# A change to a kernel

A Trainium2 kernel in raw Bass. Each change is traced through the code before it is run; then its result is given, and at the end why.

## The inputs

From the reference program:

~~~python
kernel_name = 'mk_seq_postln_d1_jaxref_r4_386a6e'
_drawn_inputs = setup_inputs
def setup_inputs(seed: int=0):
    np.random.seed(seed)
    _w = jnp.asarray
    def _L0_attn_setup():
        import jax, jax.numpy as jnp
        import numpy as np
        B, N, D = (2, 1024, 512)
        H, DH, W = (8, 128, 128)
        SCALE = 8.0
        def _l2norm(t):
            return t / jnp.maximum(jnp.linalg.norm(t, axis=-1, keepdims=True), 1e-12)
        key = jax.random.key(seed)
        ks = jax.random.split(key, 5)
        return {'x': jax.random.normal(ks[0], (B, N, D), jnp.float32), 'Wq': jax.random.normal(ks[1], (H * DH, D), jnp.float32) * 0.02, 'Wkv': jax.random.normal(ks[2], (2 * H * DH, D), jnp.float32) * 0.02, 'q_scale': jnp.ones((DH,), jnp.float32), 'k_scale': jnp.ones((DH,), jnp.float32), 'Wg': jax.random.normal(ks[3], (H, D), jnp.float32) * 0.02, 'bg': jnp.zeros((H,), jnp.float32), 'Wo': jax.random.normal(ks[4], (D, H * DH), jnp.float32) * 0.02}
    _L0_attn_in = _L0_attn_setup()
    def _L0_ffn_setup():
        import jax, jax.numpy as jnp
        import numpy as np
        B, S, DIM = (2, 512, 512)
        INTER = 256
        E = 8
        K = 2
        N_SHARED = 1
        ROUTE_SCALE = 1.0
        key = jax.random.key(seed)
        ks = jax.random.split(key, 8)
        s_in = 1.0 / np.sqrt(DIM)
        s_hid = 1.0 / np.sqrt(INTER)
        return {'x': jax.random.normal(ks[0], (B, S, DIM), dtype=jnp.float32), 'gate_w': jax.random.normal(ks[1], (E, DIM), dtype=jnp.float32) * s_in, 'w1': jax.random.normal(ks[2], (E, INTER, DIM), dtype=jnp.float32) * s_in, 'w2': jax.random.normal(ks[3], (E, DIM, INTER), dtype=jnp.float32) * s_hid, 'w3': jax.random.normal(ks[4], (E, INTER, DIM), dtype=jnp.float32) * s_in, 'ws1': jax.random.normal(ks[5], (N_SHARED * INTER, DIM), dtype=jnp.float32) * s_in, 'ws2': jax.random.normal(ks[6], (DIM, N_SHARED * INTER), dtype=jnp.float32) * s_hid, 'ws3': jax.random.normal(ks[7], (N_SHARED * INTER, DIM), dtype=jnp.float32) * s_in}
    _L0_ffn_in = _L0_ffn_setup()
    _d = {'L0_attn_x': _L0_attn_in['x'], 'L0_attn_Wq': _L0_attn_in['Wq'], 'L0_attn_Wkv': _L0_attn_in['Wkv'], 'L0_attn_q_scale': _L0_attn_in['q_scale'], 'L0_attn_k_scale': _L0_attn_in['k_scale'], 'L0_attn_Wg': _L0_attn_in['Wg'], 'L0_attn_bg': _L0_attn_in['bg'], 'L0_attn_Wo': _L0_attn_in['Wo'], 'L0_ffn_gate_w': _L0_ffn_in['gate_w'], 'L0_ffn_w1': _L0_ffn_in['w1'], 'L0_ffn_w2': _L0_ffn_in['w2'], 'L0_ffn_w3': _L0_ffn_in['w3'], 'L0_ffn_ws1': _L0_ffn_in['ws1'], 'L0_ffn_ws2': _L0_ffn_in['ws2'], 'L0_ffn_ws3': _L0_ffn_in['ws3']}
    _x0 = _d['L0_attn_x']
    _d['L0_attn_x'] = jax.random.normal(jax.random.fold_in(jax.random.key(seed), 1), (4, 1024, 512), dtype=_x0.dtype)
    del _x0
    return _d
def setup_inputs(seed=0):
    import zlib
    import numpy as np
    out = dict(_drawn_inputs(seed))
    spreads = {'L0_attn_q_scale': (1.0, 0.6), 'L0_attn_k_scale': (1.0, 0.6), 'L0_attn_bg': (0.0, 0.8)}
    factors = {'L0_attn_Wq': 2.705, 'L0_attn_Wg': 5.837}
    for name, (base, spread) in spreads.items():
        noise = np.random.default_rng([zlib.crc32(name.encode()), seed]).standard_normal(out[name].shape)
        drawn = base * np.exp(spread * noise) if base else spread * noise
        out[name] = jnp.asarray(drawn.astype(out[name].dtype))
    for name, factor in factors.items():
        out[name] = (out[name] * factor).astype(out[name].dtype)
    return out
~~~

## The kernel

This version passes the check below. Parts that the changes do not touch are left out, as marked.

~~~python
from contextlib import ExitStack
import concourse.bass as bass
from concourse import mybir
ALU = mybir.AluOpType
ACT = mybir.ActivationFunctionType
F32 = mybir.dt.float32
F32R = mybir.dt.float32r
BF16 = mybir.dt.bfloat16
U32 = mybir.dt.uint32
I32 = mybir.dt.int32
AX_X = mybir.AxisListType.X
P = 128
D = 512
DC = D // P
H = 8
T = 4096
NT = T // P
BLOCKS = 8
E = 8
I = 256
IC = I // P
EPS = 1e-5
BIG = 1e38
GRP = 512
HPG = GRP // P
# ... lines 26 to 32 stand in the diff
NQ = NX + NT
NCOL = 3 * H * P + H + E
DG = D + E
NSC = 2 * NT
RS = 24
# ... lines 38 to 44 stand in the diff
            return ctx.enter_context(nc.semaphore(name))
        def sbuf(stack, name, shape, dt=F32):
            return stack.enter_context(nc.sbuf_tensor(name, shape, dt))
        bank = [ctx.enter_context(nc.psum_tensor(f"bank{i}", [P, GRP], F32)) for i in range(8)]
        psA, psS, psT, psO, psY = bank[0:2], bank[2:4], bank[4:6], bank[6], bank[7]
# ... lines 50 to 131 left out
        sb = ExitStack()
        s3 = ExitStack()
        zs = sbuf(s3, "zs", [P, NT - S1, D])
# ... lines 135 to 142 left out
        sbuf(s1, "to_the_low_parts", [P, E, DC, GRP])
        w13_f = [sbuf(s1, f"w13_f{e}", [P, DC, GRP]) for e in range(E)]
        s1.close()
        w13h = sbuf(sb, "w13h", [P, E, DC, GRP], F32R)
        w13l = sbuf(sb, "w13l", [P, E, DC, GRP], F32R)
        slot_t = sbuf(sb, "slot_t", [P, 2 * P])
        sh13h = sbuf(sb, "sh13h", [P, DC, GRP], F32R)
        bx = sbuf(sb, "bx", [P, 4, D])
        bh = sbuf(sb, "bh", [P, 2, DC, P], F32R)
        bl = sbuf(sb, "bl", [P, 2, DC, P], F32R)
        gg = sbuf(sb, "gg", [P, 2, I])
        gTh = sbuf(sb, "gTh", [P, 2, IC, P], F32R)
        sh2h = sbuf(sb, "sh2h", [P, IC, GRP], F32R)
        eo = sbuf(sb, "eo", [P, 2, D])
        s2 = ExitStack()
        sh2_raw = sbuf(s2, "sh2_raw", [P, IC, GRP])
        s2.close()
        sh2l = sbuf(sb, "sh2l", [P, IC, GRP], F32R)
# ... lines 161 to 167 stand in the diff
        dst_u = sbuf(sb, "dst_u", [P, NX], U32)
        slot_f = sbuf(sb, "slot_f", [P, 2, NX])
        slot_w = sbuf(sb, "slot_w", [P, NX])
        expert_of = sbuf(sb, "expert_of", [P, NX], I32)
        ones_e = sbuf(sb, "ones_e", [P, E])
        jp = sbuf(sb, "jp", [P, E])
        small = sbuf(sb, "small", [P, 6, E])
        small_i = sbuf(sb, "small_i", [P, 2, E], I32)
        blk_f = sbuf(sb, "blk_f", [P, E])
        blk_u = sbuf(sb, "blk_u", [P, E], U32)
        idxc = sbuf(sb, "idxc", [P, E, 1], U32)
        dstc = sbuf(sb, "dstc", [P, E, 1], U32)
        sbuf(sb, "to_the_shared_low_part", [P, 3 * H * P // 2 - NX * (E + 7) - 14 * E])
        sh13l = sbuf(sb, "sh13l", [P, DC, GRP], F32R)
        gTl = sbuf(sb, "gTl", [P, 2, IC, P], F32R)
        sbuf(sb, "to_the_end_of_xr", [P, 2 * DG - 2 * IC * P])
        bx2 = sbuf(sb, "bx2", [P, 1, D])
        sb.close()
# ... lines 186 to 237 left out
        x2_out = [sem(f"x2_out{i}") for i in range(2)]
# ... lines 239 to 254 left out
        f_hi = sem("f_hi")
        f_lo = sem("f_lo")
# ... lines 257 to 267 left out
        dstc_s = sem("dstc_s")
        tx_s = sem("tx_s")
# ... lines 270 to 274 left out
        tg_s = sem("tg_s")
        gt_s = sem("gt_s")
# ... lines 277 to 284 stand in the diff
        gab_s = sem("gab_s")
        y_s = sem("y_s")
# ... lines 287 to 295 left out
        PROJ = ["q0", "k0", "q1", "k1", "v0", "v1", "v2"]
        QKV_COLS = {"q0": 0, "k0": H * P, "q1": GRP, "k1": H * P + GRP, "v0": 2 * H * P, "v1": 2 * H * P + GRP,
                    "v2": 2 * H * P + GRP + GRP // 2}
        QKV_WIDTH = {"v1": GRP // 2, "v2": GRP // 2 + H + E}
        PROJ_QK = ["q0", "k0", "q1", "k1"]
        W_LOADS = ["q0", "k0", "q1", "k1", "v0", "v1"]
# ... lines 302 to 304 left out
        def in_steps(eng, step):
            for s in range(3 * G):
                step(s, s % G, group=((s - 4) // G if s >= 4 else None))
            with eng.Fori(3, NG) as i:
                for j in range(G):
                    step(G * i + j, j, middle=True, group=i - 2)
        def routed(g, k):
            return 2 + RS * g + k
        def settled(eng):
            eng.sem_inc(turns[eng.engine], 1)
        def stages(s, middle):
            return (middle or s < NT), (middle or 1 <= s <= NT), (middle or s >= 2)
        def kind(q):
            return None if q < 0 or q >= NQ else "ex" if S1 <= q < S1 + NX else "sh"
        def row(q, q0):
            return q - S1 if kind(q0) == "ex" else q if q0 < S1 else q - NX
        def interior(q):
            return S1 + 4 <= q < S1 + NX - 4
# ... lines 323 to 329 stand in the diff
            b = place(q0)
            return bx[:, b, :] if b < 4 else bx2[:, b - 4, :]
        def landed(q, q0):
            if kind(q0) == "ex":
                return bxg_in[place(q0)], 4 * (row(q, q0) - q0 % 4) + 16
            return bx_in[place(q0)], 16 * (row(q, q0) // 5 + 1)
        def place_free(q, q0):
# ... lines 337 to 360 stand in the diff
        assert sorted(ORDER) == list(range(PAIRS))
        assert all(c < EARLY or at >= 2 * c + 2 - S1 for c, at in zip(ORDER, AT))
        AFTER = range(PAIRS, PAIRS + 2)
        def pair_at(q0):
            return AT.index(q0 - FIRST) if q0 - FIRST in AT else None
        def z_of(n):
            c = ORDER[n]
            return ga[:, n % 4, :, :] if c < EARLY else zs[:, 2 * c - S1:2 * c - S1 + 2, :]
# ... lines 369 to 371 left out
        def _(sp):
            sp.dma_start(xt[:, 0, :, :], xT[:, 0:P].rearrange("(c p) n -> p c n", p=P)).then_inc(xt_in[0], 16)
            for n in range(NW):
                if n >= 6:
                    sp.wait_ge(w_lo, n - 5)
                if n < 6:
                    c0 = [0, H * P, GRP, H * P + GRP, 2 * H * P, 2 * H * P + GRP][n]
# ... lines 379 to 382 left out
            def weights(e):
                src = w13T[e, :, :].rearrange("(c p) n -> p c n", p=P)
                sp.dma_start(w13_f[e][:, :, :], src).then_inc(w13_in[e], 16)
            def load(q, q0):
                sp.dma_start(rows_of(q0), x2_d[row(q, q0) * P:(row(q, q0) + 1) * P, :]).then_inc(bx_in[place(q0)], 16)
            def store_rows(w, par):
                sp.wait_ge(x2_s, w + 1)
                settled(sp)
                for dst in (x2_d, eo_d):
                    sp.dma_start(dst[bass.ds(w * P, P), :], xr[:, par, 0:D]).then_inc(x2_out[par], 16)
                sp.dma_start(eo_d[bass.ds(w * P + T, P), :], zero_d).then_inc(zero_out, 16)
            def step(s, j, middle=False, group=None):
                par = j % 2
                proj_on, attn_on, out_on = stages(s, middle)
                if middle or s + 1 < NT:
                    if middle or s >= 1:
                        sp.wait_ge(x_lo, s)
                        settled(sp)
                    sp.dma_start(xt[:, 1 - par, :, :],
                                 xT[:, bass.ds((s + 1) * P, P)].rearrange("(c p) n -> p c n", p=P))\
# ... lines 403 to 409 stand in the diff
                if middle or s >= 2:
                    sp.wait_ge(x2_out[par], 32 * (s // 2) if not middle else 16 * (s - par))
                    settled(sp)
                sp.dma_start(xr[:, par, 0:D], x[bass.ds(s * P, P), :]).then_inc(xr_in[par], 16)
                if not middle and s == 0:
                    sp.dma_start(wo_n[:, :, :], wo.rearrange("(c p) k -> p c k", p=P)).then_inc(wo_n_in, 16)
                if not middle and s == 1:
                    sp.wait_ge(kv_clear, 2)
                    sp.dma_start(zero_d.rearrange("p (h d) -> p h d", d=P), kTh[:, 1, 0:HPG, :].bitcast(F32)).then_inc(zero_in, 16)
                if not middle and s == 2:
                    sp.wait_ge(wog_s, 1)
                    sp.dma_start(sh_raw[:, :, :], w13T[E, :, :].rearrange("(c p) n -> p c n", p=P)).then_inc(sh_in, 16)
            in_steps(sp, step)
            sp.wait_ge(proj, 7 * NT)
            sp.wait_ge(x_lo, NT + 1)
            sp.wait_ge(ss_s, 4 * NT)
            for q in range(3):
                load(q, q)
            weights(0)
            sp.wait_ge(sim_s, 4 * NT)
            sp.dma_start(sh2_raw[:, :, :], w2T[E, :, :].rearrange("(c p) n -> p c n", p=P)).then_inc(sh2_in, 16)
# ... lines 431 to 436 stand in the diff
            def load_second(q, q0):
                b = q0 % 2
                if q0 >= S1 + 2:
                    sp.wait_ge(w2_lo, row(q, q0) - 1)
                    settled(sp)
                e = nc.values_load(expert_of[0:1, bass.ds(row(q, q0), 1)], engines=[mybir.EngineType.SP], min_val=0,
                                   max_val=E - 1, skip_runtime_bounds_check_because="it is a count cut off at E - 1")
                sp.dma_start(w2_raw[:, b, :, :],
                             w2T[bass.ds(e, 1), :, :].rearrange("a (c p) n -> p (a c) n", p=P)).then_inc(w2_in[b], 16)
            def load_pair(n):
# ... lines 447 to 449 left out
                for dst, src in ((ga, eo_d), (gb, eo_d[T:2 * T, :])):
                    sp.dma_start(dst[:, b, :, :],
# ... lines 452 to 463 left out
            def step(q, q0):
                par = q0 % 2
                if q0 + 1 == S1:
                    sp.wait_ge(experts_s, 1)
                if kind(q0 + 1) == "ex":
                    load_second(q + 1, q0 + 1)
                for k in ((5, 6) if q0 == 3 else (q0 + 3,)):
# ... lines 471 to 482 stand in the diff
                if pair_at(q0) is not None:
                    combine(pair_at(q0))
            tile_steps(sp, step)
            for n in AFTER:
                combine(n)
            for q in o_out:
                sp.wait_ge(q, 16 * NT // 2)
        @block.gpsimd
        def _(pool):
# ... lines 492 to 501 left out
            pool.memset(empty[:, :, 0], float(2 * T)).then_inc(tok0, 1)
# ... lines 503 to 511 left out
            pool.affine_select(out=ident[:, :], in_=ident[:, :], compare_op=ALU.not_equal, fill=1.0, base=0,
                               pattern=[[-1, P]], channel_multiplier=1).then_inc(consts, 1)
            pool.affine_select(out=mask[:, 1, :], in_=mask[:, 1, :], compare_op=ALU.is_ge, fill=BIG, base=0,
                               pattern=[[-1, P]], channel_multiplier=1).then_inc(consts, 1)
            pool.affine_select(out=mask[:, 0, :], in_=mask[:, 0, :], compare_op=ALU.is_ge, fill=BIG, base=0,
                               pattern=[[1, P]], channel_multiplier=-1).then_inc(consts, 1)
            for i in range(0, NT // 2, BLOCKS // 2):
                pool.memset(flag[:, i:i + 1], BIG).then_inc(consts, 1)
            def group_constants():
                pool.iota(rec[:, :, :, 0], pattern=[[P, G], [T, 2]], base=0, channel_multiplier=1,
                          allow_small_or_imprecise_dtypes=True).then_inc(rec_id, 1)
                pool.iota(rec_last[:, :, :, 0], pattern=[[P, G], [T, 2]], base=T - G * P, channel_multiplier=1,
# ... lines 524 to 526 left out
                pool.iota(rev[:, :], pattern=[[-1, E]], base=E, channel_multiplier=0,
                          allow_small_or_imprecise_dtypes=True).then_inc(route_const, 1)
                pool.iota(e_base[:, :], pattern=[[T, E]], base=0, channel_multiplier=0,
                          allow_small_or_imprecise_dtypes=True).then_inc(route_const, 1)
                pool.iota(carry[:, :], pattern=[[T, E]], base=0, channel_multiplier=0,
                          allow_small_or_imprecise_dtypes=True).then_inc(route_const, 1)
                pool.wait_ge(route_const, 6)
                pool.affine_select(out=tri[:, :], in_=tri[:, :], compare_op=ALU.is_ge, fill=0.0, base=-1,
                                   pattern=[[1, P]], channel_multiplier=-1).then_inc(route_const, 1)
            def table_constants():
                pool.wait_ge(wo_s, 2 * NT)
                pool.iota(jx[:, :, :], pattern=[[1, NX], [0, E]], base=0, channel_multiplier=0,
                          allow_small_or_imprecise_dtypes=True).then_inc(b_const, 1)
# ... lines 540 to 546 stand in the diff
            def scatter_records(g, tiles):
                last = isinstance(g, int) and g == NG - 1
                slots, records = (slot_last, rec_last) if last else (slot_u, rec)
# ... lines 550 to 553 left out
                for t in tiles:
                    for k in range(2):
                        pool.indirect_dma_start(out=slot_d,
                                                out_offset=bass.IndirectOffsetOnAxis(slots[:, k, t:t + 1], 0),
                                                in_=records[:, t, k, :], in_offset=None).then_inc(scat, 16)
            def next_ids(g):
                pool.wait_ge(scat, 32 * G * (g + 1))
                settled(pool)
                pool.tensor_scalar(rec[:, :, :, 0], rec[:, :, :, 0], float(G * P), None, ALU.add).then_inc(rec_id, 1)
# ... lines 563 to 576 left out
            def step(s, j, middle=False, group=None):
                par = j % 2
                proj_on, attn_on, out_on = stages(s, middle)
                power(4 * s, first=(not middle and s == 0))
                if out_on:
                    row_power(s - 2)
                power(4 * s + 1)
                if attn_on:
                    normalise(s - 1, 0)
                power(4 * s + 2)
                if attn_on:
                    normalise(s - 1, 1)
                power(4 * s + 3)
                if middle or s + 1 < NT:
                    split_x(s + 1, 1 - par, first=(not middle and s == 0))
                if not middle and s == 1:
                    group_constants()
                if j == 0 and middle:
                    next_ids(group - 1)
                if j == 1 and group is not None:
                    if not middle:
                        pool.wait_ge(tok_zero, 16)
                    scatter_records(group, range(G))
            in_steps(pool, step)
            pool.wait_ge(f_hi, 1)
# ... lines 602 to 604 left out
            normalise(NT - 1, 1)
            next_ids(NG - 3)
            row_power(NT - 1)
# ... lines 608 to 612 left out
            pool.indirect_dma_start(out=slot_t[0:NX, :], out_offset=None, in_=slot_d.rearrange("(r c) a -> r (c a)", c=P),
                                    in_offset=bass.IndirectOffsetOnAxis(blk_u[0:NX, 0:1], 0)).then_inc(tok_in, 16)
            def gather(q, q0):
# ... lines 616 to 618 left out
                pool.tensor_copy(idxc[:, b, :], idx_u[:, bass.ds(row(q, q0), 1)]).then_inc(idxc_s, 1)
                pool.wait_ge(idxc_s, row(q, q0) + 1)
                settled(pool)
# ... lines 622 to 642 stand in the diff
                pool.tensor_tensor(ga[:, b, :, :], ga[:, b, :, :], gb[:, b, :, :], ALU.add).then_inc(gab_s, 1)
            def pair_power(n):
                b = n % 2
# ... lines 646 to 648 left out
                pool.tensor_scalar(rs2[:, b, :], mv2[:, b, :, 1], EPS, None, ALU.add).then_inc(fve, 1)
# ... lines 650 to 654 left out
            def step(q, q0):
                if kind(q0 + 3) == "ex":
                    if q0 + 3 == S1:
                        pool.wait_ge(idx_s, 1)
# ... lines 659 to 664 stand in the diff
                    add_pair(0)
                if pair_at(q0) is not None:
                    n = pair_at(q0)
                    if n + 1 < PAIRS:
                        add_pair(n + 1)
                    pair_power(n)
            tile_steps(pool, step)
        @block.scalar
        def _(act):
# ... lines 674 to 678 left out
            def weight_high(n):
                act.wait_ge(w_in[n % 6], 16 * (n // 6 + 1))
                if n < 6:
                    c0 = QKV_COLS[W_LOADS[n]]
                    dst = wh[:, :, c0:c0 + GRP]
                else:
                    act.wait_ge(w_lo, 6)
                    dst = woh[:, (n - 6) * HPG:(n - 5) * HPG, 0:D]
                act.activation(dst, stage[n % 6], ACT.Copy).then_inc(w_hi, 1)
# ... lines 688 to 691 left out
            act.activation(wh[:, :, 3 * H * P + H:NCOL], wgs[:, 1, :, :], ACT.Copy).then_inc(wg_split, 1)
            weight_high(1)
            def weight_hi(e, chunks=slice(0, DC)):
                act.wait_ge(w13_in[e], 16)
                act.activation(w13h[:, e, chunks, :], w13_f[e][:, chunks, :], ACT.Copy).then_inc(f_hi, 1)
            def split_b(q, q0):
                par = q0 % 2
                act.wait_ge(tx_s, q + 1)
                if q0 >= 2:
                    act.wait_ge(h_s, q - 1)
                act.activation(bh[:, par, :, :], bank[par][:, :], ACT.Copy).then_inc(bx_hi, 1)
# ... lines 703 to 707 left out
            def heads_T(u, g, par, middle):
# ... lines 709 to 718 left out
                act.activation(kTh[:, par, g * HPG:(g + 1) * HPG, :], psT[1][:, :], ACT.Copy).then_inc(qk_hi, 1)
# ... lines 720 to 725 left out
            def p_T(u, g, first):
                for b in range(2):
# ... lines 728 to 730 left out
                    act.activation(pT[:, 2 * b:2 * b + 2, :], psT[b][:, :], ACT.Copy).then_inc(ptev, 1)
            def o_high(u, g, first):
# ... lines 733 to 735 left out
                act.activation(oh[:, g * HPG:(g + 1) * HPG, :], psO[:, :], ACT.Copy).then_inc(o_hi, 1)
            def v_copy(s, g, par, wait):
# ... lines 738 to 740 left out
                if g == 0:
                    act.activation(vv[:, par, 0:HPG, :], psA[0][:, :], ACT.Copy).then_inc(v_s, 1)
# ... lines 743 to 745 left out
                act.activation(vv[:, par, HPG + 2:H, :], psY[:, 0:GRP // 2], ACT.Copy).then_inc(v_s, 1)
# ... lines 747 to 754 left out
            def step(s, j, middle=False, group=None):
                par = j % 2
                proj_on, attn_on, out_on = stages(s, middle)
                u, w = s - 1, s - 2
                first = not middle and s == 0
                u_first = not middle and s == 1
                squares(s, 0, 4 * s, first=first)
                if first:
                    for n in (2, 3, 4):
                        weight_high(n)
                        squares(0, n - 1, n - 1)
                    for n in (5, 6, 7):
                        weight_high(n)
                    v_copy(0, 0, 0, False)
                if attn_on:
                    if u_first:
                        act.wait_ge(tok_zero, 16)
                    heads_T(u, 0, 1 - par, middle)
                    gate_exp(u, u_first)
                    heads_T(u, 1, 1 - par, middle)
                if j == 0 and group is not None:
                    route_exp(group)
                if attn_on:
                    exps(u, 0)
                if not first:
                    squares(s, 1, 4 * s + 1)
                    squares(s, 2, 4 * s + 2)
                if attn_on:
                    exps(u, 1)
                if not first:
                    squares(s, 3, 4 * s + 3)
                if u_first:
                    act.wait_ge(wog_s, 1)
                    act.activation(woh[:, :, D:DG], psO[:, 0:H * E].rearrange("p (h e) -> p h e", e=E), ACT.Copy)\
                       .then_inc(wog_hi, 1)
                if attn_on:
                    p_T(u, 0, u_first)
                    o_high(u, 0, u_first)
                if not first:
                    v_copy(s, 0, par, attn_on)
                if attn_on:
                    p_T(u, 1, False)
                    o_high(u, 1, u_first)
                v_copy(s, 1, par, attn_on)
            in_steps(act, step)
            def turned(q, q0):
                par = q0 % 2
                act.wait_ge(tg_s, q + 1)
                if q0 >= 2:
                    act.wait_ge(eo_s, q - 1)
                act.activation(gTh[:, par, :, :], bank[4 + par][:, 0:I], ACT.Copy).then_inc(gt_s, 1)
            def silu(q, q0):
# ... lines 807 to 810 left out
                act.activation(gg[:, par, :], bank[2 + par][:, 0:I], ACT.Silu).then_inc(sil_s, 1)
            def second_hi(q, q0):
                par = q0 % 2
                act.wait_ge(w2_in[par], 8 * (row(q, q0) - par) + 16)
# ... lines 815 to 823 stand in the diff
            u = NT - 1
            heads_T(u, 0, u % 2, True)
            gate_exp(u, False)
            act.wait_ge(sh_in, 16)
            act.wait_ge(proj, 7 * NT)
            act.wait_ge(x_lo, NT + 1)
            act.activation(sh13h[:, :, :], sh_raw[:, :, :], ACT.Copy).then_inc(f_hi, 1)
# ... lines 831 to 844 left out
            turned(0, 0)
            split_b(3, 3)
# ... lines 847 to 852 stand in the diff
                    if n >= 2:
                        act.wait_ge(o_out[n % 2], 32 * (n // 2))
# ... lines 855 to 859 left out
            def step(q, q0):
                par = q0 % 2
                if q0 + 1 < NQ:
                    split_b(q + 1, q0 + 1)
# ... lines 864 to 889 stand in the diff
            for n in AFTER:
                combine(n)
        @block.tensor
        def _(pe):
            def turn_tokens(q, q0):
                par = q0 % 2
                pe.wait_ge(*landed(q, q0))
                if q0 >= 2:
                    pe.wait_ge(bx_lo, q - 1)
# ... lines 899 to 909 stand in the diff
                par = q0 % 2
                pe.wait_ge(bx_lo, q + 1)
                if q0 >= 2:
                    pe.wait_ge(g_s, q - 1)
# ... lines 914 to 924 stand in the diff
                for c in chunks:
                    for k, (a, b) in enumerate(((bh, hi), (bh, lo), (bl, hi))):
                        mm = pe.matmul(bank[2 + par][:, :], a[:, par, c, :], b[:, c, :], start=(c == 0 and k == 0),
                                       stop=(c == DC - 1 and k == 2))
                if DC - 1 in chunks:
                    mm.then_inc(h_s, 1)
            def turn_g(q, q0):
# ... lines 932 to 935 left out
                for m in range(IC):
                    mm = pe.transpose(bank[4 + par][:, m * P:(m + 1) * P], gg[:, par, m * P:(m + 1) * P], ident[:, :])
                mm.then_inc(tg_s, 1)
            def expert_out(q, q0):
                par = q0 % 2
                pe.wait_ge(gt_lo, q + 1)
                if q0 >= 2:
                    pe.wait_ge(*taken(q - 2, q0 - 2))
                if q0 == 0:
                    pe.wait_ge(sh2_lo, 1)
                if kind(q0) == "ex":
                    pe.wait_ge(w2_lo, row(q, q0) + 1)
# ... lines 948 to 954 left out
                mm.then_inc(eo_s, 1)
# ... lines 956 to 1079 left out
            def step(s, j, middle=False, group=None):
                par = j % 2
                proj_on, attn_on, out_on = stages(s, middle)
                u, w = s - 1, s - 2
                first = not middle and s == 0
                u_first = not middle and s == 1
                w_first = not middle and s == 2
                counted = group if j == 1 else None
                if u_first:
                    pe.wait_ge(consts, 8)
                if first:
                    sum_gate()
                project(s, "q0", par, first)
                if attn_on:
                    turn_qk(u, 0, u_first)
                if out_on:
                    project_out(w, w_first, group=counted)
                if attn_on:
                    scores(u, 0, u_first)
                    turn_qk(u, 1, u_first)
                project(s, "k0", par, first, s_out=out_on, group=counted)
                if attn_on:
                    scores(u, 1, u_first)
                project(s, "q1", par, first)
                project(s, "k1", par, first)
                if u_first:
                    gate_of_wo()
                if attn_on:
                    turn_p(u, 0)
                project(s, "v0", par, first)
                if attn_on:
                    values(u, 0, u_first)
                    turn_p(u, 1)
                project(s, "v1", par, first)
                project(s, "v2", par, first, s_out=out_on)
                if attn_on:
                    values(u, 1, u_first)
# ... lines 1117 to 1127 left out
            pe.wait_ge(masked, 8 * NT - 2)
            hidden(0, 0)
            turn_p(u, 0)
            pe.wait_ge(masked, 8 * NT)
# ... lines 1132 to 1139 left out
            pe.wait_ge(ptev, 4 * NT)
            turn_g(0, 0)
            pe.wait_ge(rt, routed(NG - 2, 17))
            pe.wait_ge(res_s, 2 * NT - 1)
# ... lines 1144 to 1146 left out
            pe.wait_ge(o_lo, 2 * NT)
            expert_out(0, 0)
            pe.wait_ge(res_s, 2 * NT)
            expert_out(1, 1)
            def step(q, q0):
                if q0 == SLOT_Q:
                    pe.wait_ge(tok_in, 16)
                    pe.wait_ge(gt_lo, q0 - 1)
                    rows = slot_t[0:NX, :].rearrange("j (p a) -> j p a", a=2)
                    for n in range(2):
                        pe.transpose(bank[4 + q0 % 2][:, I + n * NX:I + (n + 1) * NX], rows[:, :, n], ident[0:NX, 0:NX])\
                          .then_inc(tok_turned, 1)
                if q0 + 1 < NQ:
                    turn_tokens(q + 1, q0 + 1)
                turn_g(q - 1, q0 - 1)
                if q0 < NQ:
                    hidden(q, q0)
                if q0 == 3:
                    pe.wait_ge(gt_lo, 2)
                    count_choices(NG - 1, bank[4 + q0 % 2][:, I:GRP])
                expert_out(q - 1, q0 - 1)
            tile_steps(pe, step)
        @block.vector
        def _(dve):
            dve.memset(vv[:, 1, :, :], 0.0).then_inc(kv_clear, 1)
            def weight_low(n):
                dve.wait_ge(w_hi, n + 1)
                if n < 6:
                    c0 = QKV_COLS[W_LOADS[n]]
                    hi, lo = wh[:, :, c0:c0 + GRP], wl[:, :, c0:c0 + GRP]
                else:
                    hi, lo = (q[:, (n - 6) * HPG:(n - 5) * HPG, 0:D] for q in (woh, wol))
                dve.tensor_tensor(lo, stage[n % 6], hi.bitcast(F32), ALU.subtract).then_inc(w_lo, 1)
            dve.wait_ge(gate_sum, 1)
            dve.scalar_tensor_tensor(out=wgs[:, 1, :, :], in0=psO[:, 0:E].unsqueeze(1).to_broadcast([P, DC, E]),
                                     scalar=-1.0 / D, in1=wgs[:, 1, :, :], op0=ALU.mult, op1=ALU.add)\
# ... lines 1183 to 1185 left out
            for n, cols in enumerate((slice(3 * H * P, 3 * H * P + H), slice(3 * H * P + H, NCOL))):
                ins = dve.tensor_tensor(wl[:, :, cols], wgs[:, n, :, :], wh[:, :, cols].bitcast(F32), ALU.subtract)
            ins.then_inc(wg_split, 1)
            weight_low(1)
            dve.wait_ge(small_in, 48)
            dve.scalar_tensor_tensor(out=qks[:, :], in0=qks[:, :], scalar=-8.0, in1=ksc[:, :],
# ... lines 1192 to 1198 stand in the diff
            def split_b(q, q0):
                par = q0 % 2
                dve.wait_ge(bx_hi, q + 1)
                dve.tensor_tensor(bl[:, par, :, :].rearrange("p c n -> p (c n)"), bank[par][:, :],
                                  bh[:, par, :, :].rearrange("p c n -> p (c n)").bitcast(F32), ALU.subtract)\
                   .then_inc(bx_lo, 1)
            def sums(s, j, first=False):
# ... lines 1206 to 1209 left out
                dve.tensor_reduce(ssum[:, :], sq[:, :].rearrange("p (h d) -> p h d", d=P), AX_X, ALU.add)\
# ... lines 1211 to 1250 left out
            def gate_scale(u, g, first):
# ... lines 1252 to 1255 left out
                dve.scalar_tensor_tensor(out=gden[:, c], in0=ez[:, c], scalar=1.0, in1=esum[:, c],
                                         op0=ALU.add, op1=ALU.mult).then_inc(gden_s, 1)
# ... lines 1258 to 1266 left out
            def add_gate(s, par, first=False, early=False):
# ... lines 1268 to 1273 left out
                dve.tensor_copy(xr[:, par, D:DG], psY[:, GRP // 2 + H:GRP // 2 + H + E]).then_inc(z_read, 1)
# ... lines 1275 to 1288 left out
            def layernorm_stats(src, n, bn, m, v, prev):
# ... lines 1290 to 1296 left out
                dve.tensor_scalar(vareps[:, :], mv[:, 1:2], EPS, None, ALU.add).then_inc(v, 1)
# ... lines 1298 to 1311 left out
            def finish_rows(w, par, t):
# ... lines 1313 to 1316 left out
                dve.tensor_copy(logits[:, t, :], xr[:, par, D:DG]).then_inc(lg_read, 1)
# ... lines 1318 to 1361 left out
            def step(s, j, middle=False, group=None):
# ... lines 1363 to 1401 left out
                if u_first:
                    dve.wait_ge(wog_hi, 1)
                    dve.tensor_tensor(wol[:, :, D:DG], psO[:, 0:H * E].rearrange("p (h e) -> p h e", e=E),
                                      woh[:, :, D:DG].bitcast(F32), ALU.subtract).then_inc(wog_lo, 1)
# ... lines 1406 to 1421 left out
            in_steps(dve, step)
            def gate_hidden(q, q0):
                par = q0 % 2
                dve.wait_ge(sil_s, q + 1)
                dve.tensor_tensor(gg[:, par, :], bank[2 + par][:, I:2 * I], gg[:, par, :], ALU.mult).then_inc(g_s, 1)
            def turned_low(q, q0):
                par = q0 % 2
                dve.wait_ge(gt_s, q + 1)
                if q0 == 0:
                    dve.wait_ge(x2_out[0], 32 * NT // 2)
                if q0 >= 2:
                    dve.wait_ge(eo_s, q - 1)
                dve.tensor_tensor(gTl[:, par, :, :].rearrange("p c n -> p (c n)"), bank[4 + par][:, 0:I],
                                  gTh[:, par, :, :].rearrange("p c n -> p (c n)").bitcast(F32), ALU.subtract)\
                   .then_inc(gt_lo, 1)
            def second_low(q, q0):
                par = q0 % 2
# ... lines 1439 to 1450 stand in the diff
            heads_low(u, 1, u % 2, False)
            add_rows(u - 1, 0, 1)
# ... lines 1453 to 1469 left out
            route_rank(NG - 2, psA[1][:, DG - D // 2:], NG - 1)
# ... lines 1471 to 1475 left out
            route_shift(NG - 1, 18)
            split_b(3, 3)
# ... lines 1478 to 1485 stand in the diff
                ins.then_inc(rt, 1)
                dve.wait_ge(rt, tail[0])
            def place_blocks():
                dve.wait_ge(b_const, 4)
                then(dve.tensor_tensor(small[:, 0, :], carry[:, :], e_base[:, :], ALU.subtract))
                then(dve.tensor_scalar(small_i[:, 0, :], small[:, 0, :], float(P - 1), None, ALU.add))
                then(dve.tensor_scalar(small_i[:, 1, :], small_i[:, 0, :], 7, None, ALU.arith_shift_right))
                then(dve.tensor_copy(small[:, 1, :], small_i[:, 1, :]))
                then(dve.tensor_tensor_scan(small[:, 2, :], ones_e[:, :], small[:, 1, :], 0.0, ALU.mult, ALU.add))
                then(dve.tensor_scalar(small[:, 3, :], small[:, 1, :], -1.0, float(T // P), ALU.mult, ALU.add))
                then(dve.tensor_scalar(small[:, 4, :], small[:, 2, :], jp[:, 0:1], None, ALU.is_le))
                then(dve.tensor_tensor(small[:, 5, :], small[:, 4, :], small[:, 3, :], ALU.mult))
                then(dve.tensor_reduce(blk_f[:, 0:1], small[:, 5, :], AX_X, ALU.add))
                then(dve.tensor_tensor(blk_f[:, 1:2], blk_f[:, 0:1], jp[:, 0:1], ALU.add))
                dve.tensor_copy(blk_u[:, 0:1], blk_f[:, 1:2]).then_inc(blk_s, 1)
            def place_experts():
                then(dve.tensor_tensor(jx[:, :, :], jx[:, :, :], small[:, 2, :].unsqueeze(1).to_broadcast([P, NX, E]),
                                       ALU.is_ge))
                then(dve.tensor_reduce(slot_f[:, 0, :], jx[:, :, :], AX_X, ALU.add))
                dve.tensor_scalar(expert_of[:, :], slot_f[:, 0, :], float(E - 1), None, ALU.min).then_inc(experts_s, 1)
            def slot_contents():
# ... lines 1507 to 1517 left out
                dve.tensor_scalar(idx_u[:, :], slot_f[:, 0, :], float(T - 1), None, ALU.min).then_inc(idx_s, 1)
            def total(n):
# ... lines 1520 to 1522 left out
                if ORDER[n] >= EARLY:
                    dve.wait_ge(res_s2, 2 * ORDER[n] + 2)
                    dve.tensor_tensor(z, z, ga[:, n % 4, :, :], ALU.add).then_inc(y_s, 1)
# ... lines 1526 to 1538 left out
            def step(q, q0):
                if q0 == SLOT_Q:
                    slot_contents()
# ... lines 1542 to 1551 stand in the diff
                if q0 < NQ:
                    gate_hidden(q, q0)
                if q0 == 4:
# ... lines 1555 to 1564 stand in the diff
            for n in AFTER:
                combine(n)
_INS = ["x", "xT", "wqkvT", "woT", "wo", "wgT", "bg", "qs", "ks", "gateT", "w13T", "w2T"]
def kernel(**inputs):
# ... lines 1569 to 1573 left out
    x = a["L0_attn_x"].reshape(T, D)
# ... lines 1575 to 1577 left out
    laid = {
        "x": x,
        "xT": _np.pad(x.T, ((0, 0), (0, P))),
        "wqkvT": _np.concatenate([a["L0_attn_Wq"], a["L0_attn_Wkv"]], axis=0).T,
# ... lines 1582 to 1601 left out
~~~

## The check

Each version is built for the chip and then run in the instruction-level simulator with its race detector on. The run must end, and the outputs must be finite and agree with the reference within bounds. A version can fail by a data race, a semaphore race, a deadlock, NaN or inf, wrong values, a read of memory that it has not written, or a refusal by the build. The simulator fills memory that was never written with NaN and refuses most reads of bytes that still belong to an earlier tile.

## Change 1, to the kernel above

~~~diff
--- before.py
+++ after.py
@@ -26,7 +26,6 @@
 NX = (2 * T + E * (P - 1)) // P
 NX += NX % 2
 S1 = 12
-PEEL = 16
 G = 2
 NG = NT // G
 SLOTS = E * T + NX * P
@@ -38,7 +37,7 @@
 def block_kernel(nc, x, xT, wqkvT, woT, wo, wgT, bg, qs, ks, gateT, w13T, w2T, out):
     x2_d = nc.dram_tensor("x2_d", [T, D], F32, kind="Internal").ap()
     slot_d = nc.dram_tensor("slot_d", [SLOTS, 2], F32, kind="Internal").ap()
-    eo_d = nc.dram_tensor("eo_d", [2 * T + 2 * P, D], F32, kind="Internal").ap()
+    eo_d = nc.dram_tensor("eo_d", [2 * T + 4 * P, D], F32, kind="Internal").ap()
     zero_d = nc.dram_tensor("zero_d", [P, D], F32, kind="Internal").ap()
     with ExitStack() as ctx:
         def sem(name):
@@ -161,7 +160,7 @@
         w2_raw = sbuf(sb, "w2_raw", [P, 2, IC, GRP])
         w2h = sbuf(sb, "w2h", [P, 2, IC, GRP], F32R)
         w2l = sbuf(sb, "w2l", [P, 2, IC, GRP], F32R)
-        sbuf(sb, "to_the_tables", [P, IC, GRP])
+        eo_b = sbuf(sb, "eo_b", [P, 2, D])
         jx = sbuf(sb, "jx", [P, NX, E])
         jp128 = sbuf(sb, "jp128", [P, NX])
         idx_u = sbuf(sb, "idx_u", [P, NX], U32)
@@ -277,8 +276,8 @@
         eo_s = sem("eo_s")
         res_s2 = sem("res_s2")
         wres_s = sem("wres_s")
-        eo_out = [sem(f"eo_out{i}") for i in range(2)]
-        exo_out = [sem(f"exo_out{i}") for i in range(2)]
+        eo_out = [sem(f"eo_out{i}") for i in range(4)]
+        exo_out = [sem(f"exo_out{i}") for i in range(4)]
         g_in = [sem(f"g_in{i}") for i in range(4)]
         zero_in = sem("zero_in")
         zero_out = sem("zero_out")
@@ -323,7 +322,9 @@
         def taken(q, q0):
             return (res_s2 if kind(q0) == "sh" else wres_s), row(q, q0) + 1
         def stored(q, q0):
-            return (eo_out if kind(q0) == "sh" else exo_out)[q0 % 2], 8 * (row(q, q0) - q0 % 2) + 16
+            return (eo_out if kind(q0) == "sh" else exo_out)[q0 % 4], 4 * (row(q, q0) - q0 % 4) + 16
+        def result(q0):
+            return eo[:, q0 % 4, :] if q0 % 4 < 2 else eo_b[:, q0 % 4 - 2, :]
         def place(q0):
             return (q0 + 2) % 4 if kind(q0) == "ex" else row(q0, q0) % 5
         def rows_of(q0):
@@ -337,24 +338,20 @@
             if kind(q0) == "ex" and q0 >= S1 + 4:
                 return tx_s, q - 3
             before = max(p for p in range(q0) if place(p) == place(q0))
-            return (res_s2, row(before, before) + 1) if before < S1 else (tx_s, before + 1)
+            return tx_s, before + 1
         def tile_steps(eng, step):
-            for q in range(3, S1 + PEEL):
+            for q in range(3, S1 + 4):
                 step(q, q)
-            with eng.Fori((S1 + PEEL) // 4, (S1 + NX - 4) // 4) as i:
+            with eng.Fori((S1 + 4) // 4, (S1 + NX - 4) // 4) as i:
                 for k in range(4):
-                    step(4 * i + k, S1 + PEEL + k)
+                    step(4 * i + k, S1 + 4 + k)
             for q in range(S1 + NX - 4, NQ + 1):
                 step(q, q)
         PAIRS = NT // 2
         FIRST = S1 + NX
         SLOT_Q = S1 - 3
-        SPLIT_EARLY = 2
-        SPLIT_END = S1 + 2 * (E - SPLIT_EARLY)
-        LOW_EARLY = {6: (0, 0), 7: (0, 1), 8: (1, 0), 10: (1, 1)}
-        def part_at(q0):
-            n = q0 - S1
-            return (SPLIT_EARLY + n // 2, n % 2) if 0 <= n < 2 * (E - SPLIT_EARLY) else None
+        LOW_AT = 4
+        HIGH_AT = 3
         EARLY = S1 // 2
         ORDER = [6, 0, 7, 1, 8, 9, 2, 10, 3, 11, 4, 12, 5, 13, 14, 15]
         AT = [3, 4, 5, 6, 7, 8, 10, 11, 12, 13, 14, 15, 16, 17, 18, 20]
@@ -403,7 +400,7 @@
                       .then_inc(xt_in[1 - par], 16)
                 if not middle and s == 2:
                     sp.wait_ge(zero_in, 16)
-                    for k in range(2):
+                    for k in range(4):
                         sp.dma_start(eo_d[2 * T + k * P:2 * T + (k + 1) * P, :], zero_d).then_inc(zero_out, 16)
                 if out_on:
                     store_rows(s - 2, par)
@@ -431,6 +428,8 @@
             load(3, 3)
             store_rows(NT - 2, 0)
             weights(1)
+            weights(2)
+            weights(3)
             store_rows(NT - 1, 1)
             sp.wait_ge(wo_s, 2 * NT)
             load(4, 4)
@@ -471,12 +470,11 @@
                     if kind(k) == "sh":
                         sp.wait_ge(*place_free(k, k))
                         load(k, k)
-                if 3 <= q0 < 2 * E - 1 and q0 % 2:
-                    weights((q0 + 1) // 2)
+                if 3 <= q0 < E - 1:
+                    weights(q0 + 1)
                 if q0 == FIRST + 2:
-                    for i in range(2):
-                        sp.wait_ge(exo_out[i], 16 * NX // 2)
-                        sp.wait_ge(eo_out[i], 16 * S1 // 2)
+                    for i in range(4):
+                        sp.wait_ge(exo_out[i], 16 * NX // 4)
                     sp.wait_ge(h_s, FIRST)
                     load_pair(0)
                     load_pair(1)
@@ -540,7 +538,7 @@
                 pool.memset(ones_e[:, :], 1.0).then_inc(b_const, 1)
                 pool.iota(jp[:, :], pattern=[[0, E]], base=0, channel_multiplier=1,
                           allow_small_or_imprecise_dtypes=True).then_inc(b_const, 1)
-                pool.iota(jp128[:, :], pattern=[[0, NX // 2], [P, 2]], base=0, channel_multiplier=1,
+                pool.iota(jp128[:, :], pattern=[[0, NX // 4], [P, 4]], base=0, channel_multiplier=1,
                           allow_small_or_imprecise_dtypes=True).then_inc(b_const, 1)
             def slots_at(g):
                 return routed(g, RS - 2 if isinstance(g, int) and g == NG - 1 else RS)
@@ -622,21 +620,26 @@
                 pool.indirect_dma_start(out=bx[:, b, :], out_offset=None, in_=x2_d,
                                         in_offset=bass.IndirectOffsetOnAxis(idxc[:, b, :], 0)).then_inc(bxg_in[b], 16)
             def scatter_results(q, q0):
-                par = q0 % 2
-                if q0 >= S1 + 2:
-                    pool.wait_ge(*stored(q - 2, q0 - 2))
+                if q0 >= S1 + 4:
+                    pool.wait_ge(*stored(q - 4, q0 - 4))
                     settled(pool)
-                pool.tensor_copy(dstc[:, par, :], dst_u[:, bass.ds(row(q, q0), 1)]).then_inc(dstc_s, 1)
+                pool.tensor_copy(dstc[:, q0 % 4, :], dst_u[:, bass.ds(row(q, q0), 1)]).then_inc(dstc_s, 1)
                 pool.wait_ge(*taken(q, q0))
                 settled(pool)
                 pool.wait_ge(dstc_s, row(q, q0) + 1)
                 settled(pool)
                 if q0 == S1:
-                    pool.wait_ge(zero_out, 16 * (NT + 2))
+                    pool.wait_ge(zero_out, 16 * (NT + 4))
                     for i in eo_out:
-                        pool.wait_ge(i, 16 * S1 // 2)
-                pool.indirect_dma_start(out=eo_d, out_offset=bass.IndirectOffsetOnAxis(dstc[:, par, :], 0),
-                                        in_=eo[:, par, :], in_offset=None, compute_op=ALU.add).then_inc(exo_out[par], 16)
+                        pool.wait_ge(i, 16 * S1 // 4)
+                pool.indirect_dma_start(out=eo_d, out_offset=bass.IndirectOffsetOnAxis(dstc[:, q0 % 4, :], 0),
+                                        in_=result(q0), in_offset=None, compute_op=ALU.add).then_inc(exo_out[q0 % 4], 16)
+            def z_store(k, k0):
+                if k0 == 0:
+                    for i in x2_out:
+                        pool.wait_ge(i, 32 * NT // 2)
+                pool.wait_ge(*taken(k, k0))
+                pool.dma_start(eo_d[k * P:(k + 1) * P, :], result(k0), accum_op=ALU.add).then_inc(eo_out[k0 % 4], 16)
             def add_pair(n):
                 b = n % 4
                 pool.wait_ge(g_in[b], 32 * (n // 4) + 32)
@@ -659,6 +662,9 @@
                         for i in x2_out:
                             pool.wait_ge(i, 32 * NT // 2)
                     gather(q + 3, q0 + 3)
+                for k in ((0, 1) if q0 == 3 else (q0 - 2,)):
+                    if k < S1:
+                        z_store(k, k)
                 if kind(q0 - 1) == "ex":
                     scatter_results(q - 1, q0 - 1)
                 if q0 == FIRST + 2:
@@ -815,9 +821,12 @@
                 if q0 >= S1 + 2:
                     act.wait_ge(eo_s, q - 1)
                 act.activation(w2h[:, par, :, :], w2_raw[:, par, :, :], ACT.Copy).then_inc(w2_hi, 1)
-            def z_store(k, k0):
-                act.wait_ge(*taken(k, k0))
-                act.dma_start(eo_d[k * P:(k + 1) * P, :], eo[:, k0 % 2, :]).then_inc(eo_out[k0 % 2], 16)
+            def take_shared(q, q0):
+                act.wait_ge(eo_s, q + 1)
+                if 4 <= q0 < S1:
+                    act.wait_ge(*stored(q - 4, q0 - 4))
+                dst = result(q0) if q0 < S1 else zs[:, q0 - FIRST, :]
+                act.activation(dst, bank[6 + q0 % 2][:, :], ACT.Copy).then_inc(res_s2, 1)
             def shared_second():
                 act.wait_ge(sh2_in, 16)
                 act.activation(sh2h[:, :, :], sh2_raw[:, :, :], ACT.Copy).then_inc(sh2_hi, 1)
@@ -847,6 +856,8 @@
             turned(1, 1)
             silu(2, 2)
             route_exp(NG - 1)
+            take_shared(0, 0)
+            take_shared(1, 1)
             def normalise(n):
                 act.wait_ge(fnm, n + 1)
                 for k in range(2):
@@ -864,26 +875,17 @@
                 turned(q - 1, q0 - 1)
                 if kind(q0) == "ex":
                     second_hi(q, q0)
-                if 2 <= q0 - 2 < S1:
-                    z_store(q - 2, q0 - 2)
-                if q0 in (4, 6):
-                    weight_hi(q0 // 2 - 2)
-                if part_at(q0):
-                    e, half = part_at(q0)
-                    weight_hi(e, slice(half * DC // 2, (half + 1) * DC // 2))
+                if 0 <= q0 - HIGH_AT < E:
+                    weight_hi(q0 - HIGH_AT)
                 if q0 < NQ:
                     silu(q, q0)
                 if kind(q0 - 1) == "ex":
                     act.wait_ge(eo_s, q)
-                    act.wait_ge(*stored(q - 3, q0 - 3))
-                    act.activation(eo[:, 1 - par, :], bank[6 + 1 - par][:, :], ACT.Copy,
+                    act.wait_ge(*stored(q - 5, q0 - 5))
+                    act.activation(result(q0 - 1), bank[6 + 1 - par][:, :], ACT.Copy,
                                    scale=slot_w[:, bass.ds(row(q - 1, q0 - 1), 1)]).then_inc(wres_s, 1)
-                if q0 - 1 >= FIRST:
-                    act.wait_ge(eo_s, q)
-                    act.activation(zs[:, q0 - 1 - FIRST, :], bank[6 + 1 - par][:, :], ACT.Copy).then_inc(res_s2, 1)
-                if q0 == 3:
-                    for k in range(2):
-                        z_store(k, k)
+                if kind(q0 - 1) == "sh":
+                    take_shared(q - 1, q0 - 1)
                 if pair_at(q0) is not None:
                     combine(pair_at(q0))
             tile_steps(act, step)
@@ -899,11 +901,8 @@
                 for c in range(DC):
                     mm = pe.transpose(bank[par][:, c * P:(c + 1) * P], rows_of(q0)[:, c * P:(c + 1) * P], ident[:, :])
                 mm.then_inc(tx_s, 1)
-            def expert_at(j, checked=False):
+            def expert_at(j):
                 settled(pe)
-                if checked:
-                    return nc.values_load(expert_of[0:1, bass.ds(j, 1)], engines=[mybir.EngineType.PE], min_val=0,
-                                          max_val=E - 1)
                 return nc.values_load(expert_of[0:1, bass.ds(j, 1)], engines=[mybir.EngineType.PE], min_val=0,
                                       max_val=E - 1, skip_runtime_bounds_check_because="it is a count cut off at E - 1")
             def hidden(q, q0, chunks=range(DC)):
@@ -914,11 +913,10 @@
                 if q0 == 0:
                     pe.wait_ge(sh_lo, 1)
                 if q0 == S1:
+                    pe.wait_ge(f_lo, E)
                     pe.wait_ge(experts_s, 1)
                 if kind(q0) == "ex":
-                    e = expert_at(row(q, q0), checked=(q0 < SPLIT_END + 2))
-                    if q0 < SPLIT_END + 2:
-                        pe.wait_ge(f_lo, e + 1)
+                    e = expert_at(row(q, q0))
                     hi, lo = (w[:, bass.ds(e, 1), :, :].rearrange("p a c n -> p (a c) n") for w in (w13h, w13l))
                 else:
                     hi, lo = sh13h[:, :, :], sh13l[:, :, :]
@@ -1192,7 +1190,7 @@
                                      op0=ALU.mult, op1=ALU.mult).then_inc(qks_s, 1)
             def weight_lo(e, half):
                 c = slice(half * DC // 2, (half + 1) * DC // 2)
-                dve.wait_ge(f_hi, e + 2 if e < SPLIT_EARLY else 2 * e + half + 2 - SPLIT_EARLY)
+                dve.wait_ge(f_hi, e + 2)
                 ins = dve.tensor_tensor(w13l[:, e, c, :], w13_f[e][:, c, :], w13h[:, e, c, :].bitcast(F32), ALU.subtract)
                 if half == 1:
                     ins.then_inc(f_lo, 1)
@@ -1439,12 +1437,6 @@
                 dve.wait_ge(w2_hi, row(q, q0) + 1)
                 dve.tensor_tensor(w2l[:, par, :, :], w2_raw[:, par, :, :], w2h[:, par, :, :].bitcast(F32), ALU.subtract)\
                    .then_inc(w2_lo, 1)
-            def add_residual(q, q0):
-                par = q0 % 2
-                dve.wait_ge(eo_s, q + 1)
-                if q0 >= 2:
-                    dve.wait_ge(*stored(q - 2, q0 - 2))
-                dve.tensor_tensor(eo[:, par, :], bank[6 + par][:, :], rows_of(q0), ALU.add).then_inc(res_s2, 1)
             u = NT - 1
             heads_low(u, 0, u % 2, False)
             add_rows(u - 1, 0, 0)
@@ -1478,8 +1470,6 @@
             route_slots(NG - 2)
             gate_hidden(2, 2)
             route_choose(NG - 1, last=True)
-            add_residual(0, 0)
-            add_residual(1, 1)
             tail = [2 + RS * NG - 2]
             def then(ins):
                 tail[0] += 1
@@ -1542,10 +1532,8 @@
                 if q0 + 1 < NQ:
                     split_b(q + 1, q0 + 1)
                 turned_low(q - 1, q0 - 1)
-                if q0 in LOW_EARLY:
-                    weight_lo(*LOW_EARLY[q0])
-                if part_at(q0 - 1):
-                    weight_lo(*part_at(q0 - 1))
+                if 0 <= q0 - LOW_AT < E:
+                    weight_lo(q0 - LOW_AT, 0)
                 if q0 == 3:
                     route_rank(NG - 1, bank[4 + q0 % 2][:, I:], NG)
                     route_slots(NG - 1, 18, slot_last)
@@ -1555,10 +1543,10 @@
                     place_blocks()
                 if q0 == 5:
                     place_experts()
+                if 0 <= q0 - LOW_AT < E:
+                    weight_lo(q0 - LOW_AT, 1)
                 if kind(q0) == "ex":
                     second_low(q, q0)
-                if q0 - 1 < S1:
-                    add_residual(q - 1, q0 - 1)
                 if pair_at(q0) is not None:
                     combine(pair_at(q0))
             tile_steps(dve, step)
~~~

### Trace

1. Hunks in order.
 - `PEEL = 16` goes.
 - `eo_d` grows from 2T+2P to 2T+4P rows.
 - The pad `to_the_tables` [P, IC, GRP] becomes `eo_b` [P, 2, D].
 - `eo_out` and `exo_out` go from 2 to 4 semaphores each.
 - `stored` goes to modulo 4, and `result` is new.
 - `place_free` always returns `tx_s`.
 - `tile_steps` peels to S1+4 instead of S1+16.
 - `LOW_AT` and `HIGH_AT` replace the weight tables.
 - SP: four zero stores; `weights(2)` and `weights(3)` earlier; `weights(q0 + 1)` at q0 = 3..6; the final wait on four `exo_out`.
 - Pool: `jp128` has period 4; `scatter_results` uses modulo 4; `z_store` moves here with `accum_op`.
 - Act: `take_shared` is new, `weight_hi` at q0-3, the expert copy waits `stored(q - 5, q0 - 5)`.
 - PE: one `f_lo` wait for E; the checked load goes.
 - DVE: `add_residual` goes; `weight_lo` is at q0-4.

2. Constants. NX = 9208 // 128 = 71, made even: 72. S1 = 12, FIRST = 84, NQ = 104, NT = 32. `tile_steps` now peels q = 3..15, loops i = 4..19 with q = 4i+k and q0 = 16+k, then runs 80..104. S1 and NX are multiples of 4, so q and q0 agree modulo 4.

3. Dump rows and zeros. The highest dump row from `jp128` is 2T + 3·128 + 127 = 2T + 511, inside 2T+4P. `zero_out` receives 4 increments at s = 2 and 32 from `store_rows`, so `16 * (NT + 4)` is exact. The pattern `[[0, NX // 4], [P, 4]]` has 18·4 = 72 elements, as before. Lines using `jp128` in `slot_contents` are left out.

4. `eo_b`. IC·GRP = 1024 floats and 2·D = 1024 floats, so every later address stays. Its first write is `take_shared(2, 2)` in Act step 3 after `eo_s` reaches 3, and `expert_out(1)` already follows `res_s` of 64. Which phase-one tensor shares those bytes is in omitted allocations, so it stays unresolved.

5. Does `z_store` accumulate onto a settled row? `store_rows` puts x2 into both `x2_d` and `eo_d`, with 32 per tile on `x2_out[par]`, 16 tiles each: 512 = `32 * NT // 2`. `z_store` waits for both at k0 = 0. The Trainium skill makes accumulate a GpSimd-only DMA feature and says an accumulate must wait for earlier accesses to those bytes; the first scatter waits `16 * S1 // 4` = 48 on each `eo_out`. z_store(11) comes in Pool step 13, ahead of scatter_results(12) in the same step. So the residual that `add_residual` supplied is already in the row.

6. Are `bx` rows freed early now? With `add_residual` gone, `rows_of` is read only by `turn_tokens`, which raises `tx_s`. For q0 = 5 the earlier tenant is 0, wait `tx_s` ≥ 1; for 84 it is 80, wait ≥ 81. Closed by `mm.then_inc(tx_s, 1)`.

7. Weights. `f_hi` counts 1 for `sh13h`, then e+2 for expert e, matching `dve.wait_ge(f_hi, e + 2)`. Act does expert e in step e+3, DVE in e+4, so `f_lo` reaches 8 in DVE step 11. PE waits for E before `hidden(12)`. The loads for e = 4..7 go out at SP steps 3..6, ahead of Act steps 7..10. The bytes under `w13_f[2]` and `w13_f[3]` before `wo_s` depend on omitted allocations. Four such buffers end 98304 bytes past the start of `sb`, counting the 65536-byte pad; two arrays of 4·NCOL floats, if they lie first, take 98816. That would fit, but the order is not printed.

8. `take_shared` in the peeled part. It waits `stored(q-4)` for q0 = 4..11. For q = 4 that is `eo_out[0]` ≥ 16, raised by z_store(0) in Pool step 3. For q = 11 it is `eo_out[3]` ≥ 32, raised by z_store(7) in Pool step 9. Pool step 9 waits `idx_s`, which DVE step 9 raises without Act step 12. No cycle there.

9. The expert copy: does `act.wait_ge(*stored(q - 5, q0 - 5))` hold where q0 is a loop representative? Peeled, q0 = 13 names block 8: `eo_out[0]` ≥ 4·8+16 = 48, met by z_store(0), (4), (8). q0 = 15 names block 10: `eo_out[2]` ≥ 48, met.
 In the loop k = 0 gives q0 = 16, so `kind(q0 - 1)` = kind(15) is "ex" and the wait runs with q0-5 = 11. kind(11) is "sh", because 11 < S1. So the semaphore is `eo_out[3]` on every trip, and row(q-5, 11) is q-5 by `q if q0 < S1`.
 - Trip i = 4, q = 16: 4·(11-3)+16 = 48. z_store(3), (7), (11) give exactly 48. Met.
 - Trip i = 5, q = 20: 4·(15-3)+16 = 64.
 - Trip i = 19, q = 76: 4·(71-3)+16 = 288.

10. Can `eo_out[3]` ever reach 64? The only printed increment is in `z_store`, called for `k < S1`, k ≡ 3 modulo 4: three DMAs of 16, 48. The Pool loop has q0-2 = 14..17, never below 12, and the late steps are above 77. So 64 is unreachable, and the Act queue stops in step 20. The old code peeled 16 expert blocks, so its q0-3 = 25 was "ex"; the shorter peel with a reach of five crosses into the shared blocks.

11. What follows from the stop. `wres_s` stays at 7 (blocks 12..18). PE `expert_out(21)` waits `taken(19)`, which needs 8. Pool step 20 waits `taken(19)` too. DVE and SP run dry behind them. No engine can raise `eo_out[3]`.

12. The same threshold error in Pool: `if q0 >= S1 + 4` in `scatter_results(q - 1, q0 - 1)` is false for the representative 15. At q = 20 block 19 writes `dstc[:, 3, :]` with no wait for `exo_out[3]` of block 15, whose indirect DMA uses those offsets. Has another wait covered it? The `stored` waits of Act steps 17..19 name blocks 12, 13, 14. This is a rewrite of an index buffer with no direct wait for the DMA that uses it. Block 15 was issued four steps earlier; whether it is flagged is left open.

13. Remaining places. Other loop waits use representatives in the expert range: `taken(q - 2, q0 - 2)` sees 14..17 and gather q0+3 sees 19..22. The SP final wait, 16·72/4 = 288 per `exo_out`, has the right count.

14. Weighing. The unreachable wait of 64 on `eo_out[3]` in the second trip of the Act loop holds on every schedule. The missing guard on `dstc` lies close by in time and could be reported as a data race instead; its bytes are probably consumed long before. The forecast is a hang, with the race as the main alternative.

Verdict before the run: it deadlocks (chance of passing: 3 in 100).

### Result

The version deadlocked.

~~~text
DeadlockException: Deadlock detected!
simulate(): machine quiescent with 6 timeline(s) still parked — deadlock:
  The program has branches, so an instruction said to be still to come may never run.
  Core 0: ACT is stuck at I-8685 (FusedRegOps, just before kernel.py:885): eo_out3 (Sem220) is 48 and must be >= 64. Everything found on this core that adds to it has run; PL I-1018 (DMACopy, kernel.py:642) is the last in program order.
  Core 0: PE is stuck at I-5684 (RegisterAlu, just before kernel.py:951): gt_lo (Sem194) is 20 and must be >= 21. DVE I-8199 (TensorTensor, kernel.py:1432) adds 1 on each pass of its loop, and DVE is stuck in that loop at I-8211; 28 more instructions would add to it.
  Core 0: PL is stuck at I-1097 (EventSemaphore, just before kernel.py:635): wres_s (Sem216) is 7 and must be >= 8. ACT I-2295 (Activation, kernel.py:885) adds 1 on each pass of its loop, and ACT is stuck in that loop at I-8685; 8 more instructions would add to it.
  Core 0: SP is stuck at I-338 (EventSemaphore, just before kernel.py:441): w2_lo (Sem193) is 9 and must be >= 10. DVE I-8207 (TensorTensor, kernel.py:1438) adds 1 on each pass of its loop, and DVE is stuck in that loop at I-8211; 7 more instructions would add to it.
  Core 0: DVE is stuck at I-8211 (TensorTensor, kernel.py:1200): bx_hi (Sem207) is 22 and must be >= 23. ACT I-2259 (Activation, kernel.py:708) adds 1 on each pass of its loop, and ACT is stuck in that loop at I-8685; 26 more instructions would add to it.
~~~

## Trying a fix

Steps 9 and 10 found it: ACT stuck at `eo_out3`, 48 against 64, is the second trip at q = 20, with representative 11. Peeling through 19 makes that representative 15, an expert block on `exo_out`, and also supplies step 12's missing scatter guard.

~~~diff
--- before.py
+++ after.py
@@ -341,9 +341,9 @@
             return tx_s, before + 1
         def tile_steps(eng, step):
-            for q in range(3, S1 + 4):
+            for q in range(3, S1 + 8):
                 step(q, q)
-            with eng.Fori((S1 + 4) // 4, (S1 + NX - 4) // 4) as i:
+            with eng.Fori((S1 + 8) // 4, (S1 + NX - 4) // 4) as i:
                 for k in range(4):
-                    step(4 * i + k, S1 + 4 + k)
+                    step(4 * i + k, S1 + 8 + k)
             for q in range(S1 + NX - 4, NQ + 1):
                 step(q, q)
~~~

The loop runs i = 5..19 with representatives 20..23. At q = 20 ACT waits for 16 on `exo_out[3]`, block 15's count, and at q = 76 for 4·(59-3)+16 = 240; Pool's representative 19 passes `S1 + 4`. Each `exo_out` still ends at 288. No buffer moves. The risk is a fault in the late steps, which the stop hid, or a left-out line tied to the peel. A pass is likely. Chance of passing: 86 in 100.

The patched version passed the check.

The pass confirms that the Act wait at q = 20 is now met, and that the late steps, which the stop hid, hold in the simulator; the patched version was not run on a chip. It cures the fault. It gives up part of the shorter peel: blocks 16 to 19 are unrolled again, still eight fewer than before the change. The added guard on `dstc` is not proven needed: no run tested it alone.

## Why change 1 failed

The deciding rule comes from the code: `kind` and `row` are judged on the fixed representative, so the first looped representative must lie at least the longest look-back past `S1`. Before the change the first looped representative was 28 and the reach 3, so the look-back fell on 25, well inside the expert range. A chip would hang too (not run): the Trainium skill's page on hangs names unsatisfiable semaphore waits as a cause.

The trace in hindsight. The forecast of a hang was right, and steps 9 and 10 decided it. Step 11's count for `wres_s` and Pool's stop match the message. Step 11 is false on where PE halts: "PE `expert_out(21)` waits `taken(19)`" is never reached, because PE stops one block earlier, at `gt_lo` 20 against 21, in `expert_out(20)`. It is behind DVE, which itself waits for Act's `bx_hi`. Step 13 is off by one: `expert_out` is called with `q0 - 1`, so in the loop `taken(q - 2, q0 - 2)` sees 13..16, not 14..17; all are expert blocks still, so its conclusion about that wait stands. The missing guard on `dstc` in step 12 is real in the code, and Pool passed that copy before stopping, but only the deadlock was reported. Steps 4 and 7 rested partly on omitted allocations; the patched version, with the same buffers and early loads, passed.

To carry over. When a look-back is lengthened or a peel shortened, subtract every look-back from the first looped representative and check that the result is still the same kind of block. Check too that every comparison made on a representative, such as `if q0 >= S1 + 4`, comes out as it would for the real block. Then compute the threshold for the second trip, since on the first `q` still equals its representative.
